# A change to a kernel

A Trainium2 kernel in raw Bass. Each change is traced through the code before it is run; then its result is given, and at the end why.

## The inputs

From the reference program:

~~~python
kernel_name = 'mk_seq_postln_d1_jaxref_r2_eff1e5'
_drawn_inputs = setup_inputs
def setup_inputs(seed: int=0):
    np.random.seed(seed)
    _w = jnp.asarray
    def _L0_attn_setup():
        import jax, jax.numpy as jnp
        import numpy as np
        import math
        NUM_RFS = 512
        DIM = 512
        OUT_DIM = 512
        B, S = (4, 1024)
        def _rfs(xw, ab, AB, gs):
            dot_products = jnp.einsum('...d,rd->...r', xw, ab[:, None] * gs)
            correction = (0.5 * jnp.sum(xw * xw, axis=-1))[..., None] * (ab * ab)
            return 1.0 / math.sqrt(NUM_RFS) * AB * jnp.exp(dot_products - correction)
        key = jax.random.key(seed)
        k1, k2, k3, k4 = jax.random.split(key, 4)
        x = jax.random.normal(k1, (B, S, DIM), dtype=jnp.float32) * 0.03
        input_weights = jax.random.normal(k2, (OUT_DIM, DIM), dtype=jnp.float32) * 0.03
        xis = jax.random.uniform(k3, (NUM_RFS,), dtype=jnp.float32) * 0.5
        proj_matrix = jax.random.normal(k4, (NUM_RFS, DIM), dtype=jnp.float32)
        return {'x': x, 'input_weights': input_weights, 'xis': xis, 'proj_matrix': proj_matrix}
    _L0_attn_in = _L0_attn_setup()
    def _L0_ffn_setup():
        import jax, jax.numpy as jnp
        import numpy as np
        INPUT_SIZE = 512
        OUTPUT_SIZE = 512
        key = jax.random.key(seed)
        kx, kt, kp, ktn, kpn = jax.random.split(key, 5)
        x = jax.random.normal(kx, (8, 1024, INPUT_SIZE), dtype=jnp.float32)
        theta = jax.random.normal(kt, (INPUT_SIZE, OUTPUT_SIZE), dtype=jnp.float32) * 0.02
        phi = jax.random.normal(kp, (INPUT_SIZE, OUTPUT_SIZE), dtype=jnp.float32) * 0.02
        theta_noise = jax.random.normal(ktn, (INPUT_SIZE, OUTPUT_SIZE), dtype=jnp.float32) * 0.01
        phi_noise = jax.random.normal(kpn, (INPUT_SIZE, OUTPUT_SIZE), dtype=jnp.float32) * 0.01
        return {'x': x, 'theta': theta, 'phi': phi, 'theta_noise': theta_noise, 'phi_noise': phi_noise}
    _L0_ffn_in = _L0_ffn_setup()
    _d = {'L0_attn_x': _L0_attn_in['x'], 'L0_attn_input_weights': _L0_attn_in['input_weights'], 'L0_attn_xis': _L0_attn_in['xis'], 'L0_attn_proj_matrix': _L0_attn_in['proj_matrix'], 'L0_ffn_theta': _L0_ffn_in['theta'], 'L0_ffn_phi': _L0_ffn_in['phi'], 'L0_ffn_theta_noise': _L0_ffn_in['theta_noise'], 'L0_ffn_phi_noise': _L0_ffn_in['phi_noise']}
    _x0 = _d['L0_attn_x']
    _d['L0_attn_x'] = jax.random.normal(jax.random.fold_in(jax.random.key(seed), 1), (4, 2048, 512), dtype=_x0.dtype)
    del _x0
    return _d
def setup_inputs(seed=0):
    import zlib
    import numpy as np
    out = dict(_drawn_inputs(seed))
    spreads = {}
    factors = {'L0_ffn_theta': 8.0, 'L0_ffn_theta_noise': 8.0}
    for name, (base, spread) in spreads.items():
        noise = np.random.default_rng([zlib.crc32(name.encode()), seed]).standard_normal(out[name].shape)
        drawn = base * np.exp(spread * noise) if base else spread * noise
        out[name] = jnp.asarray(drawn.astype(out[name].dtype))
    for name, factor in factors.items():
        out[name] = (out[name] * factor).astype(out[name].dtype)
    return out
~~~

## The kernel

This version passes the check below. Parts that the changes do not touch are left out, as marked.

~~~python
from contextlib import ExitStack
import numpy as np
import concourse.bass as bass
from concourse import mybir
P = 128
ALU = mybir.AluOpType
ACT = mybir.ActivationFunctionType
F32 = mybir.dt.float32
F32R = mybir.dt.float32r
EPS = 1e-5
TWO_PI_A = 6.28125
TWO_PI_B = float(np.float32(2 * np.pi - TWO_PI_A))
ROUNDER = 1.5 * 2.0**23
PI_INSIDE = float(np.nextafter(np.float32(np.pi), np.float32(0)))
HALF_PI = float(np.float32(np.pi / 2))
def build(nc, xT, x, wT, xis, gsT, theta, phi, theta_noise, phi_noise, out):
    T, D = x.shape
    R = gsT.shape[1]
    O = wT.shape[1]
    B = 512
    NB = T // B
    C = D // P
    H = C // 2
    Q = H * P
# ... lines 25 to 29 left out
    turned_dram = [nc.dram_tensor(f"turned_pair_{p}", (2 * D, P), F32, kind="Internal").ap() for p in range(2)]
    norms_dram = [nc.dram_tensor(f"token_norms_{k}", (B,), F32, kind="Internal").ap() for k in range(2)]
    with ExitStack() as ctx:
        sb = lambda name, shape, dt=F32: ctx.enter_context(nc.sbuf_tensor(name, shape, dt))
        def sb_two_views(name, shape):
            with nc.sbuf_tensor(f"plain_{name}", shape, F32) as plain:
                pass
            return sb(name, shape, F32R), plain
        bank = lambda name: ctx.enter_context(nc.psum_tensor(name, [P, 512], F32))
        sem = lambda name: ctx.enter_context(nc.semaphore(name))
# ... lines 40 to 73 left out
        def turned(whole, j):
            return whole[:, j // 2, 512 * (j % 2):512 * (j % 2) + 512]
        def sine_chunk(c, hi):
            if c < H:
                return (zT_hi if hi else zT_lo)[:, c, 4 * Q:6 * Q]
            return (low_sin_hi if hi else low_sin_lo)[:, c - H, :]
        ab = sb("ab", [P, C])
        neg_half_ab = sb("neg_half_ab", [P, C])
        AB = sb("AB", [P, C])
# ... lines 83 to 124 left out
        sums_made, sums_hi_made, T_made = sem("sums_made"), sem("sums_hi_made"), sem("T_made")
        halves_hi_made, halves_lo_made = sem("halves_hi_made"), sem("halves_lo_made")
        half_sums_made, half_sums_hi_made = sem("half_sums_made"), sem("half_sums_hi_made")
        half_sums_lo_made = sem("half_sums_lo_made")
# ... lines 129 to 146 left out
        WARM_UP = 9
        TURN_CREDIT = 2
        SQUARE_CREDIT = 2 * C
        STORE_CREDIT = 16
        PHASE_ORDER = [(j, part) for js in (range(H), range(H, C)) for part in range(2) for j in js]
        PHASE_ORDER_FIRST = [(j, part) for part in range(2) for j in range(C)]
        PLAIN = 2
        QUARTER_ORDER = ["M1", "M6", "M7", "M5", "M2", "M4", "M3"]
        QUARTER_ORDER_LAST = ["M1", "M2", "M4", "M6", "M7", "M5", "M3"]
        QUARTERS = len(QUARTER_ORDER)
        JOIN_ORDER = ["U", "V", "C22", "W", "C11", "C21", "C12"]
        JOIN_ORDER_LAST = ["U", "C11", "V", "C21", "C22", "W", "C12"]
        JOINS = len(JOIN_ORDER)
        JOIN_CREDIT = 3
        MOVED = NB - 1 - PLAIN
        HALF_SUMS = ["S1", "S2", "S3", "S4"]
        QUARTER_SUMS = ["T1", "T4", "T3", "T2"]
        SUMS_ORDER = ["T1", "T3", "T2", "T4"]
        def joins_done(b, p, order, *names):
            return 2 * JOINS * (b - PLAIN) + JOINS * p + JOIN_CREDIT + max(order.index(name) for name in names) + 1
        NORMS_ON_PE = 2
        norm_ps = [turn_ps[1], token_ps[0]]
        FIRST_EXPONENTS = [(0, 0), (0, 1), (0, 2), (1, 0), (0, 3), (1, 1), (1, 2), (1, 3)]
        first_phase_ps = [token_ps, turn_ps + project_ps]
        wide_project_ps = project_ps + turn_ps
        QUARTER_PS = [
# ... lines 173 to 175 left out
        QUARTER_PS_LAST = {"M1": token_ps[0], "M6": token_ps[1], "M7": token_ps[2], "M5": token_ps[3],
# ... lines 177 to 180 left out
            def store_norms(q, k):
                sp.wait_ge(norms_turned, q - NORMS_ON_PE + 1)
                by_square = norms_dram[k].rearrange("(c s r) -> s c r", c=C, r=32)
                for s in range(P // 32):
                    sp.dma_start(by_square[s], norm_row[32 * s:32 * s + C, k, :]).then_inc(norms_stored, 16)
            def fetch_norms(q, k):
                sp.wait_ge(norms_stored, 64 * (q - NORMS_ON_PE + 1))
                sp.dma_start(norm_bc[:, k, :], norms_dram[k].partition_broadcast(P)).then_inc(norms_loaded, 16)
            def load_theta(c):
                sp.wait_ge(gs_lo_made, c + 1)
                sp.dma_start(theta_angle[:, c, :], by_chunk(theta)[:, c, :]).then_inc(theta_loaded[c], 16)
            def load_phi(c):
                sp.dma_start(phi_angle[:, c, :], by_chunk(phi)[:, c, :]).then_inc(phi_loaded[c], 16)
            def store_out(b, j):
                sp.wait_ge(out_made, C * b + j + 1)
                sp.dma_start(out_tiles[b][j], o_tile[:, j % 2, :]).then_inc(out_stored[j % 2], 16)
            def store_squares(b, p):
                sp.wait_ge(squares_turned, 2 * (b - PLAIN) + p + 1)
                rows = turned_dram[p].rearrange("(k r) (a t) -> a r k t", r=32, t=32)
                for a in range(P // 32):
                    src = turned_squares[p][32 * a:32 * a + 32].rearrange("r i (k t) -> r (i k) t", t=32)
                    sp.dma_start(rows[a], src).then_inc(squares_stored[p], 16)
            def fetch_halves(b, p):
                sp.wait_ge(squares_stored[p], 64 * (b - PLAIN + 1))
                first, second = turned_dram[p].rearrange("(i c q) n -> i q c n", i=2, q=P)
                place = lambda lo, hi: zT_raw[:, p, lo * Q:hi * Q].rearrange("q (c n) -> q c n", n=P)
                sp.dma_start(place(0, 2), first).then_inc(halves_landed[p], 16)
                sp.dma_start(place(6, 7), second[:, 0:H]).then_inc(halves_landed[p], 16)
                sp.dma_start(place(2, 3), second[:, H:C]).then_inc(halves_landed[p], 16)
# ... lines 210 to 282 left out
            def add_noise(buf, c, noise, loaded, n):
                pool.wait_ge(loaded[c], 16)
                pool.dma_start(buf[:, c, :], by_chunk(noise)[:, c, :], accum_op=ALU.add).then_inc(noise_added[n + c], 16)
# ... lines 286 to 310 left out
            def root2(b, j):
                n = C * b + j + 1
                pool.wait_ge(mv2_made, n)
                pool.wait_ge(damp_made, 2 * (b + 1))
                pool.tensor_tensor(var_eps2[:, j:j + 1], mv2[:, j, 1:2], damp[:, j:j + 1], ALU.add).then_inc(var2_made, 1)
                pool.wait_ge(var2_made, n)
                pool.tensor_tensor(rstd2[:, j:j + 1], var_eps2[:, j:j + 1], neg_half[:, 0:1], ALU.pow).then_inc(rstd2_made, 1)
            def make_damp(b, var_made):
                pool.wait_ge(var_made, C * b if var_made is mv_made else C)
                pool.tensor_tensor(damp[:, :], mv[:, :, 1], eps[:, :], ALU.add).then_inc(damp_made, 1)
                pool.wait_ge(damp_made, 2 * b + 1)
                pool.tensor_tensor(damp[:, :], damp[:, :], eps[:, :], ALU.mult).then_inc(damp_made, 1)
            def sum_chunks(k, raw):
                pool.wait_ge(sine_made, 4 * C)
                pool.tensor_tensor(chunk_sums[k], raw[:, 0:H, :], raw[:, H:C, :], ALU.add).then_inc(chunk_sums_made, 1)
                pool.wait_ge(chunk_sums_made, 2 * k + 1)
                pool.tensor_tensor(chunk_sums[k][:, 0, :], chunk_sums[k][:, 0, :], chunk_sums[k][:, 1, :],
                                   ALU.add).then_inc(chunk_sums_made, 1)
            def pair_sum(b, p):
                pool.wait_ge(square_done, 2 * C * b + C * p + C + SQUARE_CREDIT)
                pool.tensor_tensor(parts[:, p, :, 0, :], parts[:, p, :, 0, :], parts[:, p, :, 1, :], ALU.add).then_inc(sum_made, 2)
            def pair_residual2(b, p):
                pool.wait_ge(mag_made, C * b + 2 * p + 2)
                pool.tensor_tensor(parts[:, p, :, 0, :], z[:, 2 * p:2 * p + 2, :], parts[:, p, :, 0, :], ALU.add).then_inc(y2_made, 2)
            def pair_scale2(b, p):
                n = C * b + 2 * p + 2
                both = slice(2 * p, 2 * p + 2)
                pool.wait_ge(mv2_made, n)
                pool.wait_ge(damp_made, 2 * b + 2)
                pool.tensor_tensor(var_eps2[:, both], mv2[:, both, 1], damp[:, both], ALU.add).then_inc(var2_made, 2)
                pool.tensor_tensor(neg_mean2[:, both], mv2[:, both, 0], minus_one[:, :], ALU.mult).then_inc(neg_mean2_made, 2)
                pool.wait_ge(var2_made, n)
                pool.tensor_tensor(rstd2[:, both], var_eps2[:, both], neg_half[:, :], ALU.pow).then_inc(rstd2_made, 2)
                pool.wait_ge(rstd2_made, n)
                pool.wait_ge(neg_mean2_made, n - C)
                pool.tensor_tensor(shift2[:, both], neg_mean2[:, both], rstd2[:, both], ALU.mult).then_inc(shift2_made, 2)
# ... lines 347 to 358 left out
            def step(b, behind_plain=False):
                if not behind_plain:
                    pair_sum(b - 1, 1)
                pair_scale2(b - 1, 0)
                pair_scale2(b - 1, 1)
                make_damp(b, mv_made)
                pair_sum(b, 0)
                pair_residual2(b, 0)
# ... lines 367 to 377 left out
        def _(act):
            act.sem_inc(square_done, SQUARE_CREDIT)
            def sum_square(q, j, slot, k):
                n = C * (q - NORMS_ON_PE) + j
                if not (isinstance(q, int) and n == 0):
                    act.wait_ge(sumsq_done, n)
                nc.scalar.activation(unused[:, :], x_tok[:, slot, j, :], ACT.Square,
                                     accum_out=norm_col[:, k, j:j + 1]).then_inc(sumsq_done, 1)
            def square_columns(q, c, src):
                nc.scalar.activation(squares[q][c], src[:, c, :], ACT.Square).then_inc(squares_made, 1)
            def copy_norms(q):
                act.wait_ge(norm_done, q + 1)
                nc.scalar.activation(norm_bc[:, q % 2, :], norm_ps[q][:, :], ACT.Copy).then_inc(norm_copied, 1)
            def split_hi(b, raw):
                act.wait_ge(xT_loaded, 16 * (b + 1))
                for c in range(C):
                    nc.scalar.activation(xT_hi[:, c, :], raw[:, c, :], ACT.Copy).then_inc(xT_hi_made, 1)
# ... lines 395 to 406 left out
            def weights(j, n):
                k = n % 2
                act.wait_ge(expo_made, n + 1)
                nc.scalar.activation(W_raw[:, k, :], expo[:, k, :], ACT.Exp, scale=ab[:, j:j + 1]).then_inc(exp_done, 2)
                act.wait_ge(exp_done, 2 * (n + 1))
                act.wait_ge(W_scale_made, 1)
                nc.scalar.activation(W_hi[:, j, :], W_raw[:, k, :], ACT.Copy,
                                     scale=W_scale[:, j:j + 1]).then_inc(W_hi_made, 1)
            def features(n, j, k=None):
                exponents = F_raw[:, j, :] if k is None else expo[:, k, :]
                act.wait_ge(expo_made, n + 1)
                nc.scalar.activation(F_hi[:, j, :], exponents, ACT.Exp, scale=ab[:, j:j + 1]).then_inc(exp_done, 1)
                nc.scalar.activation(F_raw[:, j, :], exponents, ACT.Exp, scale=ab[:, j:j + 1]).then_inc(exp_done, 1)
# ... lines 420 to 432 left out
            def sine(angles, raw, c, hi, n):
                act.wait_ge(angle_made, n + c + 1)
                nc.scalar.activation(hi, angles[:, c, :], ACT.Sin).then_inc(sine_made, 1)
                nc.scalar.activation(raw[:, c, :], angles[:, c, :], ACT.Sin).then_inc(sine_made, 1)
            def cosine(c):
                sine(theta_angle, theta_turns, c, cos_hi[:, c, :], 0)
            def round_columns(h):
                both = slice(H * h, H * h + H)
                nc.scalar.activation(xT_hi[:, both, :], xT_raw[:, both, :], ACT.Copy).then_inc(xT_hi_made, H)
            def first_step():
                def round_turned(j):
                    act.wait_ge(turn_done, j + 1)
                    nc.scalar.activation(turned(zT_hi, j), turn_ps[j % 2][:, :], ACT.Copy).then_inc(zT_hi_made, 1)
                def square(j, part):
                    act.wait_ge(phase_done, PHASE_ORDER_FIRST.index((j, part)) + 1)
                    nc.scalar.activation((re2_first, im2_first)[part][:, j, :], first_phase_ps[part][j][:, :],
                                         ACT.Square).then_inc(square_done, 1)
                def magnitude(j):
                    act.wait_ge(sum_made, j + 1)
                    nc.scalar.activation(mag_first[:, j, :], re2_first[:, j, :], ACT.Sqrt).then_inc(mag_made, 1)
                def token_mean(j):
                    act.wait_ge(y_made, j + 1)
                    if j:
                        act.wait_ge(neg_mean1_made, j)
                    nc.scalar.activation(o_tile[:, 0, :], z[:, j, :], ACT.Copy, scale=-1.0 / D,
                                         accum_out=neg_mean1[:, j:j + 1]).then_inc(neg_mean1_made, 1)
                def token_variance(j):
                    act.wait_ge(z_made, j + 1)
                    if j:
                        act.wait_ge(first_var_made, j)
                    nc.scalar.activation(o_tile[:, 1, :], z[:, j, :], ACT.Square, scale=float(D)**-0.5,
                                         accum_out=mv[:, j, 1:2]).then_inc(first_var_made, 1)
# ... lines 465 to 506 left out
            def pair_roots(b, p):
                act.wait_ge(sum_made, C * b + 2 * p + 2)
                nc.scalar.activation(parts[:, p, :, 0, :], parts[:, p, :, 0, :], ACT.Sqrt).then_inc(mag_made, 2)
            def norm2(b, j):
                p, i = j // 2, j % 2
                act.wait_ge(shift2_made, C * (b - 1) + j + 1)
                act.wait_ge(out_stored[i], 32 * b + 16 * p + STORE_CREDIT)
                nc.scalar.activation(o_tile[:, i, :], parts[:, p, i, 0, :], ACT.Identity, scale=rstd2[:, j:j + 1],
                                     bias=shift2[:, j:j + 1]).then_inc(out_made, 1)
            def second_step():
                b = 1
                def round_centred(n, hi, raw):
                    act.wait_ge(centred, H * (n + 1))
                    nc.scalar.activation(hi, raw, ACT.Copy).then_inc(centred_hi_made, 1)
                def round_turned(j):
                    act.wait_ge(turn_done, C * b + j + 1)
                    nc.scalar.activation(turned(zT_hi, j), turn_ps[j % 2][:, :], ACT.Copy).then_inc(zT_hi_made, 1)
# ... lines 524 to 534 left out
                def square(j, part):
                    use = PHASE_ORDER.index((j, part))
                    if j >= 2:
                        act.wait_ge(out_made, 2 * part + (j - 2) + 1)
                    act.wait_ge(phase_done, 2 * C * b + use + 1)
                    nc.scalar.activation(parts[:, j // 2, j % 2, part, :], token_ps[use % 4][:, :],
                                         ACT.Square).then_inc(square_done, 1)
                def round_sums(name):
                    k = QUARTER_SUMS.index(name)
                    both = slice(H * k, H * k + H)
                    act.wait_ge(sums_made, SUMS_ORDER.index(name) + 1)
                    nc.scalar.activation(T_hi[:, both, :], plain_T_lo[:, both, :], ACT.Copy).then_inc(sums_hi_made, 1)
# ... lines 547 to 567 left out
            def step(b, pair, slot, more, ahead):
# ... lines 569 to 571 left out
                def round_halves(p):
                    act.wait_ge(halves_landed[p], 48 * (s + 1))
                    nc.scalar.activation(zT_hi[:, p, 0:3 * Q], zT_raw[:, p, 0:3 * Q], ACT.Copy).then_inc(halves_hi_made, 1)
                def round_first(p):
                    act.wait_ge(turn_done, C * PLAIN + 2 * p + 1)
                    nc.scalar.activation(zT_hi[:, p, 0:2 * Q], turn_ps[0][:, :], ACT.Copy).then_inc(halves_hi_made, 1)
                def round_second(p):
                    act.wait_ge(turn_done, C * PLAIN + 2 * p + 2)
                    nc.scalar.activation(zT_raw[:, p, 6 * Q:7 * Q], turn_ps[1][:, 0:Q], ACT.Copy).then_inc(halves_hi_made, 1)
                    nc.scalar.activation(zT_hi[:, p, 2 * Q:3 * Q], turn_ps[1][:, Q:2 * Q], ACT.Copy).then_inc(halves_hi_made, 1)
                def round_half_sums(p):
                    act.wait_ge(half_sums_made, 8 * s + 4 * p + 4)
                    nc.scalar.activation(zT_hi[:, p, 3 * Q:7 * Q], zT_raw[:, p, 3 * Q:7 * Q],
                                         ACT.Copy).then_inc(half_sums_hi_made, 1)
                def copy_first(p):
                    act.wait_ge(quarter_done, 2 * QUARTERS * s + QUARTERS * p + order.index("M1") + 1)
                    from_bank = (QUARTER_PS[p] if more else QUARTER_PS_LAST)["M1"]
                    nc.scalar.activation(parts[:, p, 0, 0, :], from_bank[:, :], ACT.Copy).then_inc(first_copied, 1)
                def square_tile(p, i):
                    act.wait_ge(joined, joins_done(b, p, join_order, *(("C11", "C12"), ("C21", "C22"))[i]))
                    nc.scalar.activation(parts[:, p, i, :, :], parts[:, p, i, :, :], ACT.Square).then_inc(square_done, 2)
                def load_table(function):
                    nc.scalar.activation(table_sink[:, :], ab[:, 0:1], function)
# ... lines 595 to 638 left out
                def square_part(name, i, part):
                    act.wait_ge(joined, joins_done(b, 1, join_order, name))
                    nc.scalar.activation(parts[:, 1, i, part, :], parts[:, 1, i, part, :], ACT.Square).then_inc(square_done, 1)
# ... lines 642 to 658 left out
        def _(pe):
            pe.sem_inc(joined, JOIN_CREDIT)
            def project_part(o, c, j, rhs_hi, rhs_lo):
                cols = slice(j * P, (j + 1) * P)
                nc.tensor.matmul(o, gs_hi[:, c, cols], rhs_hi[:, c, :], start=(c == 0), stop=False)
                nc.tensor.matmul(o, gs_hi[:, c, cols], rhs_lo[:, c, :], start=False, stop=False)
                return nc.tensor.matmul(o, gs_lo[:, c, cols], rhs_hi[:, c, :], start=False, stop=(c == C - 1))
            def project(j, bank):
                for c in range(C):
                    last = project_part(bank[:, :], c, j, xT_hi, xT_lo)
                last.then_inc(project_done, 1)
# ... lines 670 to 687 left out
            def sum_norms(q):
                nc.tensor.matmul(norm_ps[q][:, :], ones[:, :], squares[q][0], start=True, stop=True).then_inc(norm_done, 1)
# ... lines 690 to 702 left out
            def mix_part(j, c):
                cols = slice(j * P, (j + 1) * P)
                o = token_ps[j][:, :]
                nc.tensor.matmul(o, F_hi[:, c, cols], W_hi[:, c, :], start=(c == 0), stop=False)
                nc.tensor.matmul(o, F_hi[:, c, cols], W_lo[:, c, :], start=False, stop=False)
                return nc.tensor.matmul(o, F_lo[:, c, cols], W_hi[:, c, :], start=False, stop=(c == C - 1))
            def mix(b, j):
                for c in range(C):
                    last = mix_part(j, c)
                last.then_inc(mix_done, 1)
            def transposes(j):
                for c in range(C):
                    last = nc.tensor.transpose(turn_ps[j % 2][:, c * P:(c + 1) * P], z[:, j, c * P:(c + 1) * P], ident[:, :])
                last.then_inc(turn_done, 1)
            def plain_turn(b, j):
                if b == 0:
                    pe.wait_ge(z_made, j + 1)
                else:
                    pe.wait_ge(y_made, C * b + j + 1)
                pe.wait_ge(zT_made, C * b + j - 1 + TURN_CREDIT)
                if b == 0:
                    pe.wait_ge(ident_made, 2)
                transposes(j)
            def turn(b, j):
                pe.wait_ge(y_made, C * b + j + 1)
                if j >= 2:
                    pe.wait_ge(half_sums_made, 8 * (b - PLAIN) + 4)
                transposes(j)
            def phase_part(o, j, part, c):
                hi, lo = (cos_hi[:, c, :], cos_lo[:, c, :]) if part == 0 else (sine_chunk(c, True), sine_chunk(c, False))
                s = slice(c * P, (c + 1) * P)
                nc.tensor.matmul(o, turned(zT_hi, j)[:, s], hi, start=(c == 0), stop=False)
                nc.tensor.matmul(o, turned(zT_hi, j)[:, s], lo, start=False, stop=False)
                return nc.tensor.matmul(o, turned(zT_lo, j)[:, s], hi, start=False, stop=(c == C - 1))
# ... lines 737 to 803 left out
            def half(p, k):
                cols = [slice(k * Q + i * P, k * Q + (i + 1) * P) for i in range(H)]
                return [zT_hi[:, p, s] for s in cols], [zT_lo[:, p, s] for s in cols]
            def quarter(hi, lo, at):
                return [hi[:, at + i, :] for i in range(H)], [lo[:, at + i, :] for i in range(H)]
            def quarter_product(o, left, right):
                for i in range(H):
                    nc.tensor.matmul(o, left[0][i], right[0][i], start=(i == 0), stop=False)
                    nc.tensor.matmul(o, left[0][i], right[1][i], start=False, stop=False)
                    last = nc.tensor.matmul(o, left[1][i], right[0][i], start=False, stop=(i == H - 1))
                last.then_inc(quarter_done, 1)
            def half_sum(p, name):
                return half(p, 3 + HALF_SUMS.index(name))
            def quarter_sum(name):
                return quarter(T_hi, T_lo, H * QUARTER_SUMS.index(name))
# ... lines 819 to 866 left out
            def last_pair_products(b, p):
                s = b - PLAIN
                o = lambda name: QUARTER_PS_LAST[name][:, :]
                for name in QUARTER_ORDER_LAST:
                    if name == "M1":
                        pe.wait_ge(halves_lo_made, 2 * MOVED + 2 * p + 1)
                        if p == 0:
                            pe.wait_ge(y_made, C * b + 1)
# ... lines 875 to 900 left out
                    if name == "M4":
                        pe.wait_ge(halves_lo_made, 2 * MOVED + 2 * p + 2)
                        pe.wait_ge(first_copied, 2 * s + p + 1)
                        quarter_product(o(name), half(p, 2), quarter_sum("T4"))
# ... lines 905 to 911 left out
            BEFORE_MIX = [("U",), ("U",), ("V",), ("W", "C22")]
            BEFORE_PROJECT = [("C11",), ("C21",), ("C12",), ("C12",)]
# ... lines 914 to 930 left out
            def last_step(b):
                pe.wait_ge(F_made, C * (b + 1))
                for j in range(C - 1):
                    pe.wait_ge(joined, joins_done(b - 1, 1, JOIN_ORDER, *BEFORE_MIX[j]))
                    mix(b, j)
                pe.wait_ge(joined, joins_done(b - 1, 1, JOIN_ORDER, "C12"))
                turn(b, 0)
                mix(b, C - 1)
                turn(b, 1)
                last_pair_products(b, 0)
                last_pair_products(b, 1)
# ... lines 942 to 948 left out
        def _(dve):
# ... lines 950 to 952 left out
            def lower(dst, whole, hi):
                return tt(dst, whole, hi.bitcast(F32), ALU.subtract)
            def exponent(n, j, k, bank, to):
                dve.wait_ge(project_done, n + 1)
                stt(out=to, in0=norm_bc[:, k, :], scalar=neg_half_ab[:, j:j + 1],
                    in1=bank[:, :], op0=ALU.mult, op1=ALU.add).then_inc(expo_made, 1)
            def split_features(n, j):
                dve.wait_ge(exp_done, 2 * (n + 1))
                lower(F_lo[:, j, :], F_raw[:, j, :], F_hi[:, j, :]).then_inc(F_made, 1)
            def split_lo(b, c, raw):
                dve.wait_ge(xT_hi_made, C * b + c + 1)
                lower(xT_lo[:, c, :], raw[:, c, :], xT_hi[:, c, :]).then_inc(xT_lo_made, 1)
# ... lines 965 to 983 left out
            def scale_W(j, k):
                dve.wait_ge(W_hi_made, j + 1)
                stt(out=W_lo[:, j, :], in0=W_raw[:, k, :], scalar=W_scale[:, j:j + 1],
                    in1=W_hi[:, j, :].bitcast(F32), op0=ALU.mult, op1=ALU.subtract).then_inc(W_made, 1)
# ... lines 988 to 1007 left out
            def reduce_angle(angles, whole_turns, c, n):
                nonlocal steps
                dve.wait_ge(turns_made, n + c + 1)
                if n:
                    tt(angles[:, c, :], angles[:, c, :], whole_turns[:, c, :], ALU.add).then_inc(angle_step, 1)
                    steps += 1
                    dve.wait_ge(angle_step, steps)
                stt(out=angles[:, c, :], in0=whole_turns[:, c, :], scalar=TWO_PI_B / TWO_PI_A, in1=angles[:, c, :],
                    op0=ALU.mult, op1=ALU.add).then_inc(angle_step, 1)
                steps += 1
                dve.wait_ge(angle_step, steps)
                ts(angles[:, c, :], angles[:, c, :], PI_INSIDE, -PI_INSIDE, ALU.min, ALU.max).then_inc(angle_made, 1)
            def split_cosine(c):
                dve.wait_ge(sine_made, 2 * (c + 1))
                lower(cos_lo[:, c, :], theta_turns[:, c, :], cos_hi[:, c, :]).then_inc(cos_made, 1)
            def split_sine(c):
                dve.wait_ge(sine_made, 2 * (C + c + 1))
                lower(sine_chunk(c, False), phi_turns[:, c, :], sine_chunk(c, True)).then_inc(sin_made, 1)
            def turn_norms(q, k):
                dve.wait_ge(sumsq_done, C * (q - NORMS_ON_PE + 1))
                nc.vector.transpose(norm_row[:, k, :], norm_col[:, k, :]).then_inc(norms_turned, 1)
# ... lines 1029 to 1031 left out
            def halves(n, j, src, src_made, st, st_made):
                dve.wait_ge(src_made, n)
                nc.vector.bn_stats(st[:, j, :], src).then_inc(st_made, 1)
            def moments(j, st, m, m_made):
                nc.vector.bn_aggr(m[:, j, :], st[:, j, :]).then_inc(m_made, 1)
            def normalise(n, j, dst, src, root_made, m, root, dst_made):
                dve.wait_ge(root_made, n)
                ts(dst, src, m[:, j, 0:1], root[:, j:j + 1], ALU.subtract, ALU.mult).then_inc(dst_made, 1)
            def first_residual2(j):
                dve.wait_ge(mag_made, j + 1)
                tt(mag_first[:, j, :], z[:, j, :], mag_first[:, j, :], ALU.add).then_inc(y2_made, 1)
            def first_stats2(j):
                halves(j + 1, j, mag_first[:, j, :], y2_made, stats2, stats2_made)
            def first_moments2(j):
                dve.wait_ge(stats2_made, j + 1)
                moments(j, stats2, mv2, mv2_made)
            def first_norm2(j):
                dve.wait_ge(out_stored[j % 2], 16 * (j // 2) + STORE_CREDIT)
                normalise(j + 1, j, o_tile[:, j % 2, :], mag_first[:, j, :], rstd2_made, mv2, rstd2, out_made)
            def residual1(b, slot, j):
                dve.wait_ge(mix_done, C * b + j + 1)
                tt(z[:, j, :], token_ps[j][:, :], x_tok[:, slot, j, :], ALU.add).then_inc(y_made, 1)
            def stats1(b, j):
                halves(C * b + j + 1, j, z[:, j, :], y_made, stats, stats_made)
            def stats1_made(b, j):
                dve.wait_ge(stats_made, C * (b - 1) + j + 1)
            def moments1(j):
                moments(j, stats, mv, mv_made)
            def take_mean(j):
                dve.wait_ge(neg_mean1_made, j + 1)
                ts(z[:, j, :], z[:, j, :], neg_mean1[:, j:j + 1], None, ALU.add).then_inc(z_made, 1)
            def split_turned(b, j):
                dve.wait_ge(zT_hi_made, C * b + j + 1)
                lower(turned(zT_lo, j), turn_ps[j % 2][:, :], turned(zT_hi, j)).then_inc(zT_made, 1)
            def next_exponent(b, slot, j, banks=project_ps + project_ps):
                if j >= 2:
                    dve.wait_ge(exp_done, 2 * (C * (b + 2) + j - 1))
                exponent(C * (b + 2) + j, j, slot, banks[j], expo[:, j % 2, :])
            def pair_stats2(b, p, i):
                dve.wait_ge(y2_made, C * b + 2 * p + 2)
                nc.vector.bn_stats(stats2[:, 2 * p + i, :], parts[:, p, i, 0, :]).then_inc(stats2_made, 1)
            def pair_stats2_made(b, p):
                dve.wait_ge(stats2_made, C * b + 2 * p + 2)
            def pair_moments2(p):
                for i in range(2):
                    moments(2 * p + i, stats2, mv2, mv2_made)
            def split_columns(b, h):
                both = slice(H * h, H * h + H)
                dve.wait_ge(xT_hi_made, C * b + H * h + H)
                lower(xT_lo[:, both, :], xT_raw[:, both, :], xT_hi[:, both, :]).then_inc(xT_lo_made, H)
            def split_feature_pair(n, h):
                both = slice(H * h, H * h + H)
                dve.wait_ge(exp_done, 2 * (n + 1))
                lower(F_lo[:, both, :], F_raw[:, both, :], F_hi[:, both, :]).then_inc(F_made, H)
            def first_step():
                b, slot = 0, 0
                dve.wait_ge(x_loaded[slot], 16)
                residual1(b, slot, 0)
                residual1(b, slot, 1)
                take_mean(0)
                residual1(b, slot, 2)
                reduce_angle(theta_angle, theta_turns, 0, 0)
                take_mean(1)
                residual1(b, slot, 3)
                dve.wait_ge(norms_loaded, 16)
                next_exponent(b, slot, 0)
                split_turned(b, 0)
                take_mean(2)
                take_mean(3)
                next_exponent(b, slot, 1)
                reduce_angle(theta_angle, theta_turns, 1, 0)
                split_turned(b, 1)
                split_cosine(0)
                split_turned(b, 2)
                reduce_angle(theta_angle, theta_turns, 2, 0)
                split_turned(b, 3)
                split_cosine(1)
                reduce_angle(theta_angle, theta_turns, 3, 0)
                split_cosine(2)
                reduce_angle(phi_angle, phi_turns, 0, C)
                split_cosine(3)
                reduce_angle(phi_angle, phi_turns, 1, C)
                split_sine(0)
                reduce_angle(phi_angle, phi_turns, 2, C)
                split_sine(1)
                reduce_angle(phi_angle, phi_turns, 3, C)
                split_sine(2)
                turn_norms(3, 1)
                split_sine(3)
                for j in range(2, C):
                    exponent(2 * C + j, j, slot, project_ps[j % 2], F_raw[:, j, :])
                split_features(2 * C, 0)
                split_features(2 * C + 1, 1)
                split_features(2 * C + 2, 2)
                split_features(2 * C + 3, 3)
                def add_squares(j):
                    dve.wait_ge(square_done, C + j + 1 + SQUARE_CREDIT)
                    tt(re2_first[:, j, :], re2_first[:, j, :], im2_first[:, j, :], ALU.add).then_inc(sum_made, 1)
                add_squares(0)
                add_squares(1)
                add_squares(2)
                first_residual2(0)
                first_residual2(1)
                add_squares(3)
            def second_step():
                b, slot = 1, 1
                dve.wait_ge(x_loaded[slot], 16)
                def centre(k):
                    raw = (theta_turns, phi_turns)[k]
                    dve.wait_ge(mean_done, k + 1)
                    for c in range(C):
                        stt(out=raw[:, c, :], in0=turn_ps[k][:, :], scalar=-1.0 / D, in1=raw[:, c, :],
                            op0=ALU.mult, op1=ALU.add).then_inc(centred, 1)
                def split_centred(n, lo, raw, hi):
                    dve.wait_ge(centred_hi_made, n + 1)
                    lower(lo, raw, hi).then_inc(centred_lo_made, 1)
                for j in range(2):
                    dve.wait_ge(y2_made, j + 1)
                    residual1(b, slot, j)
                split_columns(2, 0)
                split_columns(2, 1)
                centre(0)
                first_residual2(2)
                dve.wait_ge(y2_made, 3)
                residual1(b, slot, 2)
                centre(1)
                first_residual2(3)
                dve.wait_ge(y2_made, 4)
                residual1(b, slot, 3)
                stats1(b, 0)
                stats1_made(b, 0)
                dve.wait_ge(damp_made, 1)
                moments1(0)
                dve.wait_ge(norms_loaded, 32)
                next_exponent(b, slot, 0)
                split_centred(0, cos_lo[:, 0:H, :], theta_turns[:, 0:H, :], cos_hi[:, 0:H, :])
                split_turned(b, 0)
                stats1(b, 1)
                stats1_made(b, 1)
                moments1(1)
                next_exponent(b, slot, 1)
                split_centred(1, cos_lo[:, H:C, :], theta_turns[:, H:C, :], cos_hi[:, H:C, :])
                split_features(C * (b + 2), 0)
                split_turned(b, 1)
                stats1(b, 2)
                stats1_made(b, 2)
                moments1(2)
                next_exponent(b, slot, 2)
                split_centred(2, zT_lo[:, :, 4 * Q:6 * Q], phi_turns[:, 0:H, :], zT_hi[:, :, 4 * Q:6 * Q])
                split_features(C * (b + 2) + 1, 1)
                split_turned(b, 2)
                next_exponent(b, slot, 3)
                split_centred(3, low_sin_lo[:, :, :], phi_turns[:, H:C, :], low_sin_hi[:, :, :])
                split_features(C * (b + 2) + 2, 2)
                split_turned(b, 3)
                stats1(b, 3)
                stats1_made(b, 3)
                moments1(3)
                first_stats2(0)
                first_stats2(1)
                first_moments2(0)
                first_moments2(1)
                split_features(C * (b + 2) + 3, 3)
                upper_cos, lower_cos, upper_sin, lower_sin = [plain_T_lo[:, H * k:H * k + H, :] for k in range(4)]
                T1, T4, T3, T2 = upper_cos, lower_cos, upper_sin, lower_sin
                tt(T1, upper_sin, upper_cos, ALU.subtract).then_inc(sums_made, 1)
                dve.wait_ge(sums_made, 1)
                tt(T3, lower_sin, upper_sin, ALU.subtract).then_inc(sums_made, 1)
                first_norm2(0)
                first_norm2(1)
                dve.wait_ge(sums_made, 2)
                tt(T2, lower_sin, T1, ALU.subtract).then_inc(sums_made, 1)
                dve.wait_ge(sums_made, 3)
                tt(T4, lower_cos, T2, ALU.subtract).then_inc(sums_made, 1)
                first_stats2(2)
                first_stats2(3)
                first_moments2(2)
                first_moments2(3)
                def split_sums(name):
                    k = QUARTER_SUMS.index(name)
                    both = slice(H * k, H * k + H)
                    dve.wait_ge(sums_hi_made, SUMS_ORDER.index(name) + 1)
                    lower(T_lo[:, both, :], plain_T_lo[:, both, :], T_hi[:, both, :]).then_inc(T_made, 1)
                split_sums("T1")
                pair_sum(b, 0)
                split_sums("T3")
                turn_norms(b + 3, 0)
                first_norm2(2)
                first_norm2(3)
                split_sums("T2")
                pair_residual2(b, 0)
                split_sums("T4")
                pair_sum(b, 1)
                split_columns(b + 2, 0)
            def pair_sum(b, p):
                dve.wait_ge(square_done, 2 * C * b + C * p + C + SQUARE_CREDIT)
                tt(parts[:, p, :, 0, :], parts[:, p, :, 0, :], parts[:, p, :, 1, :], ALU.add).then_inc(sum_made, 2)
            def pair_residual2(b, p):
                dve.wait_ge(mag_made, C * b + 2 * p + 2)
                tt(parts[:, p, :, 0, :], z[:, 2 * p:2 * p + 2, :], parts[:, p, :, 0, :], ALU.add).then_inc(y2_made, 2)
            def step(b, pair, slot, more, ahead, behind_plain=False):
                s = b - PLAIN
                order = QUARTER_ORDER if more else QUARTER_ORDER_LAST
                join_order = JOIN_ORDER if more else JOIN_ORDER_LAST
                def turn_squares(p):
                    both = slice(2 * p, 2 * p + 2)
                    dve.wait_ge(y_made, C * b + 2 * p + 2)
                    nc.vector.transpose(turned_squares[p], z[:, both, :]).then_inc(squares_turned, 1)
                def sum_halves(p, A11, A12, A21, A22):
                    n = 8 * s + 4 * p
                    S1, S2, S3, S4 = [zT_raw[:, p, (3 + k) * Q:(4 + k) * Q] for k in range(4)]
                    tt(S1, A22, A21, ALU.add).then_inc(half_sums_made, 1)
                    tt(S3, A11, A21, ALU.subtract).then_inc(half_sums_made, 1)
                    dve.wait_ge(half_sums_made, n + 1)
                    tt(S2, S1, A11, ALU.subtract).then_inc(half_sums_made, 1)
                    dve.wait_ge(half_sums_made, n + 3)
                    tt(S4, A12, S2, ALU.subtract).then_inc(half_sums_made, 1)
                def landed_half_sums(p):
                    dve.wait_ge(halves_landed[p], 48 * (s + 1))
                    sum_halves(p, *[zT_raw[:, p, k * Q:(k + 1) * Q] for k in (0, 1, 6, 2)])
                def split_halves(p):
                    dve.wait_ge(halves_hi_made, 2 * s + p + 1)
                    dve.wait_ge(half_sums_made, 8 * s + 4 * p + 4)
                    lower(zT_lo[:, p, 0:3 * Q], zT_raw[:, p, 0:3 * Q], zT_hi[:, p, 0:3 * Q]).then_inc(halves_lo_made, 1)
                def split_first(p):
                    dve.wait_ge(halves_hi_made, 2 * MOVED + 3 * p + 1)
                    lower(zT_lo[:, p, 0:2 * Q], turn_ps[0][:, :], zT_hi[:, p, 0:2 * Q]).then_inc(halves_lo_made, 1)
                def split_second(p):
                    dve.wait_ge(halves_hi_made, 2 * MOVED + 3 * p + 3)
                    lower(zT_lo[:, p, 2 * Q:3 * Q], turn_ps[1][:, Q:2 * Q], zT_hi[:, p, 2 * Q:3 * Q]).then_inc(halves_lo_made, 1)
                def half_sums(p):
                    sum_halves(p, turn_ps[0][:, 0:Q], turn_ps[0][:, Q:2 * Q], zT_raw[:, p, 6 * Q:7 * Q], turn_ps[1][:, Q:2 * Q])
                def split_half_sums(p):
                    dve.wait_ge(half_sums_hi_made, 2 * s + p + 1)
                    lower(zT_lo[:, p, 3 * Q:7 * Q], zT_raw[:, p, 3 * Q:7 * Q], zT_hi[:, p, 3 * Q:7 * Q]).then_inc(half_sums_lo_made, 1)
                def after(p, name):
                    dve.wait_ge(quarter_done, 2 * QUARTERS * s + QUARTERS * p + order.index(name) + 1)
                def joins(p, name):
                    dve.wait_ge(joined, joins_done(b, p, join_order, name))
                def product(p, name):
                    return (QUARTER_PS[p] if more else QUARTER_PS_LAST)[name][:, :]
                def join_u(p):
                    dve.wait_ge(first_copied, 2 * s + p + 1)
                    after(p, "M6")
                    tt(parts[:, p, 0, 1, :], product(p, "M6"), parts[:, p, 0, 0, :], ALU.add).then_inc(joined, 1)
                def join_v(p):
                    dve.wait_ge(out_made, C * (b - 1) + 2 * p + 2)
                    after(p, "M7")
                    joins(p, "U")
                    tt(parts[:, p, 1, 0, :], product(p, "M7"), parts[:, p, 0, 1, :], ALU.add).then_inc(joined, 1)
                def join_w(p):
                    after(p, "M5")
                    tt(parts[:, p, 0, 1, :], product(p, "M5"), parts[:, p, 0, 1, :], ALU.add).then_inc(joined, 1)
                def join_c11(p):
                    after(p, "M2")
                    tt(parts[:, p, 0, 0, :], product(p, "M2"), parts[:, p, 0, 0, :], ALU.add).then_inc(joined, 1)
                def join_c12(p):
                    after(p, "M3")
                    joins(p, "W")
                    tt(parts[:, p, 0, 1, :], product(p, "M3"), parts[:, p, 0, 1, :], ALU.add).then_inc(joined, 1)
                def join_c21(p):
                    after(p, "M4")
                    joins(p, "V")
                    tt(parts[:, p, 1, 0 if more else 1, :], product(p, "M4"), parts[:, p, 1, 0, :], ALU.add).then_inc(joined, 1)
                def join_c22(p):
                    after(p, "M5")
                    joins(p, "V" if more else "C21")
                    tt(parts[:, p, 1, 1 if more else 0, :], product(p, "M5"), parts[:, p, 1, 0, :], ALU.add).then_inc(joined, 1)
                dve.wait_ge(x_loaded[slot], 16 * (pair + 1))
                if behind_plain:
                    dve.wait_ge(y2_made, C * (b - 1) + 2)
                    residual1(b, slot, 0)
                    pair_stats2(b - 1, 0, 0)
                    residual1(b, slot, 1)
                    turn_squares(0)
                    split_columns(b + 1, 1)
                    pair_stats2(b - 1, 0, 1)
                    pair_stats2_made(b - 1, 0)
                    stats1(b, 0)
                    pair_moments2(0)
                    stats1_made(b, 0)
                    dve.wait_ge(damp_made, 2 * b - 1)
                    moments1(0)
                else:
                    pair_stats2(b - 1, 0, 1)
                    pair_stats2_made(b - 1, 0)
                    residual1(b, slot, 0)
                    pair_moments2(0)
                    stats1(b, 0)
                    stats1_made(b, 0)
                    residual1(b, slot, 1)
                    moments1(0)
                if more:
                    if not behind_plain:
                        turn_squares(0)
                    pair_residual2(b - 1, 1)
                    pair_stats2(b - 1, 1, 0)
                    residual1(b, slot, 2)
                    pair_stats2(b - 1, 1, 1)
                    pair_stats2_made(b - 1, 1)
                    stats1(b, 1)
                    pair_moments2(1)
                    stats1_made(b, 1)
                    residual1(b, slot, 3)
                    moments1(1)
                    turn_squares(1)
                    stats1(b, 2)
                    stats1_made(b, 2)
                    stats1(b, 3)
                    moments1(2)
                    stats1_made(b, 3)
                    dve.wait_ge(norms_loaded, 16 * (b + 2 - NORMS_ON_PE + 1))
                    next_exponent(b, slot, 0, wide_project_ps)
                    moments1(3)
                    next_exponent(b, slot, 1, wide_project_ps)
                    landed_half_sums(0)
                    split_halves(0)
                    next_exponent(b, slot, 2, wide_project_ps)
                    split_half_sums(0)
                    next_exponent(b, slot, 3, wide_project_ps)
                    landed_half_sums(1)
                    split_halves(1)
                    split_half_sums(1)
                    split_feature_pair(C * (b + 2) + 1, 0)
                    split_feature_pair(C * (b + 2) + 3, 1)
                    join_u(0)
                    join_v(0)
                    join_c22(0)
                    join_w(0)
                    join_c11(0)
                    join_c21(0)
                    join_c12(0)
                    if ahead:
                        split_columns(b + 2, 0)
                        split_columns(b + 2, 1)
                        turn_norms(b + 3, 1 - slot)
                    join_u(1)
                    join_v(1)
                    join_c22(1)
                    join_w(1)
                    join_c11(1)
                    join_c21(1)
                    join_c12(1)
                    pair_stats2(b, 0, 0)
                    return
                stats1(b, 1)
                stats1_made(b, 1)
                pair_residual2(b - 1, 1)
                moments1(1)
                pair_stats2(b - 1, 1, 0)
                pair_stats2(b - 1, 1, 1)
                pair_stats2_made(b - 1, 1)
                residual1(b, slot, 2)
                pair_moments2(1)
                stats1(b, 2)
                stats1_made(b, 2)
                split_first(0)
                moments1(2)
                residual1(b, slot, 3)
                split_second(0)
                stats1(b, 3)
                stats1_made(b, 3)
                moments1(3)
                half_sums(0)
                split_half_sums(0)
                split_first(1)
                split_second(1)
                join_u(0)
                join_c11(0)
                half_sums(1)
                join_v(0)
                join_c21(0)
                join_c22(0)
                join_w(0)
                join_c12(0)
                split_half_sums(1)
                join_u(1)
                join_c11(1)
                join_v(1)
                join_c21(1)
                join_c22(1)
                join_w(1)
                join_c12(1)
            first_step()
            second_step()
            for slot in range(2):
                step(PLAIN + slot, 1, slot, True, True, behind_plain=(slot == 0))
            with dve.Fori(2, NB // 2 - 1) as pair:
                for slot in range(2):
                    step(pair * 2 + slot, pair, slot, True, True)
            step(NB - 2, NB // 2 - 1, 0, True, False)
            step(NB - 1, NB // 2 - 1, 1, False, False)
            b, n = NB - 1, C * NB - 2
            pair_stats2(b, 0, 0)
            dve.wait_ge(sum_made, C * NB - 1)
            dve.wait_ge(square_done, 2 * C * NB + SQUARE_CREDIT)
            tt(parts[:, 1, 0, 0, :], parts[:, 1, 0, 0, :], parts[:, 1, 0, 1, :], ALU.add).then_inc(sum_made, 1)
            pair_stats2(b, 0, 1)
            pair_stats2_made(b, 0)
            pair_moments2(0)
            dve.wait_ge(mag_made, C * NB)
            tt(parts[:, 1, 0, 0, :], z[:, 2, :], parts[:, 1, 0, 0, :], ALU.add).then_inc(y2_made, 1)
            for i in range(2):
                dve.wait_ge(*((y2_made, n + 1), (last_residual_made, 1))[i])
                nc.vector.bn_stats(stats2[:, 2 + i, :], parts[:, 1, i, 0, :]).then_inc(stats2_made, 1)
                dve.wait_ge(stats2_made, n + i + 1)
                moments(2 + i, stats2, mv2, mv2_made)
            for i in range(2):
                normalise(n + i + 1, 2 + i, z[:, i, :], parts[:, 1, i, 0, :], rstd2_made, mv2, rstd2, last_out_made)
def kernel(**inputs):
    import concourse.bacc as _bacc
    from concourse.bass_utils import run_bass_kernel_spmd as _run
    x = np.asarray(inputs["L0_attn_x"])
    tokens = x.reshape(-1, x.shape[-1])
    w = np.asarray(inputs["L0_attn_input_weights"])
    gs = np.asarray(inputs["L0_attn_proj_matrix"])
    laid = {
        "xT": tokens.T, "x": tokens, "wT": w.T, "xis": inputs["L0_attn_xis"], "gsT": gs.T,
        "theta": inputs["L0_ffn_theta"], "phi": inputs["L0_ffn_phi"],
        "theta_noise": inputs["L0_ffn_theta_noise"], "phi_noise": inputs["L0_ffn_phi_noise"],
    }
    nc = _bacc.Bacc("TRN2", target_bir_lowering=False, num_devices=1)
    arrays, args = {}, []
    for name, a in laid.items():
        a = np.ascontiguousarray(a)
        arrays[f"in_{name}"] = a
        args.append(nc.dram_tensor(f"in_{name}", a.shape, mybir.dt.from_np(a.dtype), kind="ExternalInput").ap())
    args.append(nc.dram_tensor("out_tokens", tokens.shape, F32, kind="ExternalOutput").ap())
    build(nc, *args)
    r = _run(nc, [arrays], core_ids=[0])
    return r.results[0]["out_tokens"].reshape(x.shape)
~~~

## The check

Each version is built for the chip and then run in the instruction-level simulator with its race detector on. The run must end, and the outputs must be finite and agree with the reference within bounds. A version can fail by a data race, a semaphore race, a deadlock, NaN or inf, wrong values, a read of memory that it has not written, or a refusal by the build. The simulator fills memory that was never written with NaN and refuses most reads of bytes that still belong to an earlier tile.

## Change 1, to the kernel above

~~~diff
--- before.py
+++ after.py
@@ -1260,6 +1260,7 @@
                     dve.wait_ge(halves_hi_made, 2 * MOVED + 3 * p + 3)
                     lower(zT_lo[:, p, 2 * Q:3 * Q], turn_ps[1][:, Q:2 * Q], zT_hi[:, p, 2 * Q:3 * Q]).then_inc(halves_lo_made, 1)
                 def half_sums(p):
+                    dve.wait_ge(halves_hi_made, 2 * MOVED + 3 * p + 2)
                     sum_halves(p, turn_ps[0][:, 0:Q], turn_ps[0][:, Q:2 * Q], zT_raw[:, p, 6 * Q:7 * Q], turn_ps[1][:, Q:2 * Q])
                 def split_half_sums(p):
                     dve.wait_ge(half_sums_hi_made, 2 * s + p + 1)
@@ -1388,11 +1389,11 @@
                 split_first(0)
                 moments1(2)
                 residual1(b, slot, 3)
+                half_sums(0)
                 split_second(0)
                 stats1(b, 3)
                 stats1_made(b, 3)
                 moments1(3)
-                half_sums(0)
                 split_half_sums(0)
                 split_first(1)
                 split_second(1)
~~~

### Trace

1. Hunk 1 adds `dve.wait_ge(halves_hi_made, 2 * MOVED + 3 * p + 2)` at the head of `half_sums(p)`. That function reads `turn_ps[0]`, `turn_ps[1][:, Q:2 * Q]` and `zT_raw[:, p, 6Q:7Q]`. Hunk 2 moves `half_sums(0)` in the last step from after `moments1(3)` to before `split_second(0)`. Tokens, shapes and names are otherwise unchanged.

2. Count check. Moved steps run b = 2 to NB-2, which is NB-3 = MOVED of them, with two `round_halves` each, so `halves_hi_made` reaches 2·MOVED. In the last step `round_first(0)` adds 1. `round_second(0)` adds 1 after copying `turn_ps[1][:, 0:Q]` to `zT_raw[:, 0, 6Q:7Q]`, then 1 more after copying `turn_ps[1][:, Q:2 * Q]` to `zT_hi[:, 0, 2Q:3Q]`. So +2 means A21 is in SBUF and +3 means the second copy has also read the bank. For p = 1 these become +5 and +6.

3. Is A21 written before S1 and S3 read it? S1 = A22 + A21 and S3 = A11 - A21 come after the +2 wait, so the zT_raw read is covered. S4 writes zT_raw 6Q:7Q over A21. `dve.wait_ge(half_sums_made, n + 3)` puts it behind S1, S3 and S2. Each of the four operations has at most one PSUM input, so the operands are legal.

4. Can the new wait hang? It needs `turn_done` for `turn(b, 1)`. PE runs `turn(b, 0)`, `mix(b, C - 1)`, `turn(b, 1)`. These need y_made up to j = 1 and joins of the previous step; `residual1(b, slot, 3)`, just ahead on DVE, needs only that mix. `split_second(0)`, formerly at this very place, waited for +3, a later value from the same ACT function. No new cycle appears in the printed lines. The exact ACT order in `step` is left out.

5. Is there a semaphore race? The printed increments of `halves_hi_made` are all on ACT, whose queue is FIFO, and the threshold is one ACT count. Nothing else printed can meet it early.

6. Who else uses bank turn_ps[1] when S1 starts? S1 reads `turn_ps[1][:, Q:2 * Q]` on DVE as soon as the count is 2·MOVED + 2. At that count ACT still owes `nc.scalar.activation(zT_hi[:, p, 2 * Q:3 * Q], turn_ps[1][:, Q:2 * Q], ACT.Copy)`, which reads the same columns. Before the change, `split_second(0)` waited for `2 * MOVED + 3 * p + 3` ahead of `half_sums(0)` on DVE, so ACT was finished with the bank. That guard now comes after S1. Nothing printed orders the two accesses. The Trainium skill's PSUM page says ScalarE and VectorE on one bank and quadrant at once collide, two reads included, and that colliding readers mostly get wrong data.

7. Would they overlap in time? `mix(b, 3)` is issued before `turn(b, 1)`, so `residual1(3)` can run while PE transposes and ACT makes its first copy. DVE then plausibly stands at the new wait, released by the increment just ahead of ACT's second copy. S1 and that copy both stream 256 columns from one bank. Overlap is the expected schedule.

8. Second suspicion: does PE overwrite turn_ps[1] before `split_second(0)` reads it? `turn(b, j)` for j >= 2 waits for y_made and `half_sums_made >= 8 * (b - PLAIN) + 4`. `residual1(3)` is already done and the four half sums now precede `split_second(0)`. Formerly the half sums' count implied that `split_second(0)` had been issued earlier and that ACT's copy was done. Now the count reaches its value while `lower(zT_lo..., turn_ps[1][:, Q:2 * Q], ...)` may still be pending. `transposes(3)` writes turn_ps[1], so `turn`'s own waits no longer protect the read.

9. Could another PE wait cover step 8? M4 for p = 0 waits for `halves_lo_made >= 2 * MOVED + 2`, which includes `split_second(0)`. The placing of the `turn` calls inside `last_pair_products` is left out, so this second hazard stays possible rather than shown. M4's wait does nothing for step 6.

10. `half_sums(1)` still follows `split_second(1)`, which waits for +6, so its added +5 wait is redundant there. `split_half_sums(0)` waits on ACT's rounding of the sums and stays after them. Both close.

11. Forecast: counts, operands and progress hold, but ACT's second copy and DVE's S1 access bank turn_ps[1] unordered, a PSUM bank conflict. The possible overwrite by `turn(b, 3)` is the same class. The remaining doubt is whether two reads of one bank are reported. A data race is expected first.

Verdict before the run: it fails with a data race (chance of passing: 27 in 100).

### Result

The version failed with a data race.

~~~text
PsumBankConflict: PSUM bank conflict (core 0): DVE READ(turn_ps1) and the earlier Activation READ(turn_ps1) both use PSUM bank 3, partitions 0-31, and nothing orders them: the earlier instruction is Activation instruction #552 and engine DVE is only synchronized with Activation instructions through #551.
Prior Instruction I-1171 : ACT Activation out=[dt.float32r@zT_hi_set+512:[[3584, 128], [1, 256]]] in=[dt.float32@turn_ps1_set+256:[[512, 128], [1, 256]], 0, 1, 0] func=ActivationFunctionType.Copy  update:S[halves_hi_made]++1
Current Instruction I-3740 : DVE TensorTensor wait:S[halves_hi_made]>=28 out=[dt.float32@plain_zT_lo_set+768:[[3584, 128], [1, 256]]] in=[dt.float32@turn_ps1_set+256:[[512, 128], [1, 256]], dt.float32@plain_zT_lo_set+1536:[[3584, 128], [1, 256]]] op=AluOpType.add  update:S[half_sums_made]++1
~~~

## Trying a fix

Step 6 found this fault. The wait in the message, `halves_hi_made` >= 28, is 2·13 + 2, which covers Activation only through #551. Copy #552 (I-1171) also reads `turn_ps1`, and nothing orders S1 (I-3740) behind it, so +3 is needed. Step 8's overwrite also needs a PE wait for `split_second(0)`.

~~~diff
--- before.py
+++ after.py
@@ -728,4 +728,5 @@
                 if j >= 2:
                     pe.wait_ge(half_sums_made, 8 * (b - PLAIN) + 4)
+                    pe.wait_ge(halves_lo_made, 2 * (b - PLAIN) + 2)
                 transposes(j)
             def phase_part(o, j, part, c):
@@ -1261,5 +1262,5 @@
                     lower(zT_lo[:, p, 2 * Q:3 * Q], turn_ps[1][:, Q:2 * Q], zT_hi[:, p, 2 * Q:3 * Q]).then_inc(halves_lo_made, 1)
                 def half_sums(p):
-                    dve.wait_ge(halves_hi_made, 2 * MOVED + 3 * p + 2)
+                    dve.wait_ge(halves_hi_made, 2 * MOVED + 3 * p + 3)
                     sum_halves(p, turn_ps[0][:, 0:Q], turn_ps[0][:, Q:2 * Q], zT_raw[:, p, 6 * Q:7 * Q], turn_ps[1][:, Q:2 * Q])
                 def split_half_sums(p):
~~~

Count 29 puts S1 behind both ACT copies, and `split_second(0)` waited for that count at the same place before, so DVE gains no new dependency. PE's added count, 2·13 + 2, is reached by `split_second(0)`, which the old half sums already followed, so no cycle is expected. It keeps `transposes(3)` off `turn_ps[1]`. The half sums stay ahead of `split_second(0)` as intended. Left-out users of these counts are the small remaining risk. Chance of passing: 93 in 100.

The patched version passed the check.

The run confirms that the checker accepts the count +3 with the move kept; the patched version was not run on a chip. That count cures the fault and gives up only S1's early start beside ACT's second copy. The cause's "also needs a PE wait for `split_second(0)`" is a guess at left-out lines: step 9 left that hazard open. The PE hunk may be more order than needed. For j = 2 it is more than step 8 asks, since `transposes(2)` writes `turn_ps[0]` and `split_second(0)` reads `turn_ps[1]`.

## Why change 1 failed

The rule that decides the case comes from the Trainium skill's PSUM page: two engines must not access one bank and quadrant at once, reads against reads included. The page reports error 1004 and mostly wrong reader data on silicon, so an overlap on a chip would be a real fault. Whether these two reads overlap there was not run.

Before the change, `split_second(0)` and its wait stood ahead of `half_sums(0)` on DVE and protected S1.

The trace in hindsight. The forecast of a data race was right, and step 6 decided it. The result settles the doubt whether the checker reports two reads of one bank.

Step 7's overlap is a guess about timing; the message shows missing order only. Steps 4 and 9 touch left-out lines: ACT's order and the `turn` calls in `last_pair_products`. The second hazard, `turn(b, 3)` overwriting `turn_ps[1]` before `split_second(0)` reads it, drew no report, but the failing run's message names only one fault and the patched version carries a PE wait against it, so neither run settles it. If M4's printed `halves_lo_made` wait already stands ahead of that left-out call, `turn(b, 3)` does not need the PE wait.

To carry over. When a PSUM access moves ahead of a block whose wait also guarded it, count which increment follows the other engine's last earlier access to that bank and quadrant, reads included, and not only the increment that makes the operand ready.
